# A change to a kernel

A Trainium2 kernel in raw Bass. Each change is traced through the code before it is run; then its result is given, and at the end why.

## The inputs

From the reference program:

~~~python
kernel_name = 'mk_rec_standalone_d1_rec_r8_7a23cd'
~~~

The reference program's inputs, by name, type and shape:

~~~text
r_dense_inputs: float32 [2048, 13]
r_sparse_inputs: int32 [2048, 26]
L0_rec_emb_tables: float32 [26, 12500, 64]
L0_rec_bot_W0: float32 [13, 512]
L0_rec_bot_b0: float32 [512]
L0_rec_bot_g0: float32 [512]
L0_rec_bot_beta0: float32 [512]
L0_rec_bot_W1: float32 [512, 256]
L0_rec_bot_b1: float32 [256]
L0_rec_bot_g1: float32 [256]
L0_rec_bot_beta1: float32 [256]
L0_rec_bot_W2: float32 [256, 64]
L0_rec_bot_b2: float32 [64]
L0_rec_bot_g2: float32 [64]
L0_rec_bot_beta2: float32 [64]
L0_rec_top_W0: float32 [415, 512]
L0_rec_top_b0: float32 [512]
L0_rec_top_g0: float32 [512]
L0_rec_top_beta0: float32 [512]
L0_rec_top_W1: float32 [512, 256]
L0_rec_top_b1: float32 [256]
L0_rec_top_g1: float32 [256]
L0_rec_top_beta1: float32 [256]
L0_rec_top_W2: float32 [256, 1]
L0_rec_top_b2: float32 [1]
L0_rec_top_g2: float32 [1]
L0_rec_top_beta2: float32 [1]
~~~

## The kernel

This version passes the check below. Parts that the changes do not touch are left out, as marked.

~~~python
from contextlib import ExitStack
import concourse.bass as bass
from concourse import mybir
F32 = mybir.dt.float32
F32R = mybir.dt.float32r
I32 = mybir.dt.int32
U32 = mybir.dt.uint32
ALU = mybir.AluOpType
ACT = mybir.ActivationFunctionType
P = 128
B = 2048
NF = 26
V = NF + 1
D = 64
VOCAB = 12500
DENSE = 13
H0, H1 = 512, 256
K0, K1 = H0 // P, H1 // P
EPS = 1e-5
QUAD = 32
NQ = P // QUAD
ZC = 7
UNIT = P // 2
PARTS = B // (2 * UNIT)
SLOTS = 3
# ... lines 26 to 32 stand in the diff
GROUPS = -(-TP // GROUP)
RX = UNIT // NQ
ZM = NF
CHUNK = 512
CHUNKS = B // CHUNK
LB = CHUNK // P
LROW = QUAD // LB
PW = NF
SP_SLOT = SLOTS - 1
SP_PAIR = TP - 1
SP_LAST = 2
SP_SETS = LOOPS + SP_LAST
SP_BATCH = 16
SP_ORDER = (("part", 0, 0, 128),
            ("last", 0, 0, 96),
            ("part", 1, 0, 128),
            ("last", 0, 96, 128),
            ("part", 2, 0, 128),
            ("last", 1, 0, 64),
            ("part", 3, 0, 128),
            ("last", 1, 64, 128),
            ("part", 4, 0, 128))
FIRST_COLS = slice(0, SLOTS * PW)
LATER_COLS = slice(SLOTS * PW, PARTS * PW)
PARAMS = {}
for _net in ("bot", "top"):
    for _layer, _w in ((0, K0), (1, K1), (2, 1)):
# ... lines 60 to 63 left out
def group_pairs(g):
    return range(g * GROUP, min((g + 1) * GROUP, TP))
def quadrant_columns(q, c0=0, c1=ZC):
    return range(q + NQ * c0, min(q + NQ * c1, NF), NQ)
def group_tiles(k0, k1):
    return k0 // 2, (k1 + 1) // 2
def rec_program(nc, idx, sp_idx, table, dense_t, params, identity, bw0, bw1, bw2, tw0x, twx, tw1, out):
    ctx = ExitStack()
    with ctx:
# ... lines 73 to 76 left out
        def sem(name):
            return ctx.enter_context(nc.semaphore(name))
        idx_raw = sb("idx_raw", [P, PARTS * PW], I32)
        idx_neg = sb("idx_neg", [P, PARTS * PW])
        idx_wrapped = sb("idx_wrapped", [P, PARTS * PW])
        idx_clamped = sb("idx_clamped", [P, (PARTS + SLOTS) * PW])
        table_base = sb("table_base", [P, PW], I32)
        stage = sb("stage", [P, SLOTS, PW], U32)
# ... lines 85 to 88 left out
        emb_sp = sb("emb_sp", [P, SP_LAST, D])
        emb = sb("emb", [P, SLOTS, TP, 2, D])
        emb_last = emb[:, LAST_SLOT, :, :, :].rearrange("p k h d -> p (k h d)").rearrange(
            "p (h k d) -> p h k d", h=2, k=TP)
        TT = sb("TT", [P, UNIT, V])
        TT_last = sb("TT_last", [D, UNIT, QUAD])
        Zs = sb("Zs", [P, ZC, 2 * UNIT])
        x_all = sb("x_all", [P, B])
        h0_part = sb("h0_part", [P, K0, 2 * UNIT])
        hidden0 = {"hi": sb("hidden0_hi", [P, K0, B], F32R), "lo": sb("hidden0_lo", [P, K0, B], F32R)}
# ... lines 99 to 101 left out
        ident = sb("ident", [P, P])
        bw0_sb = sb("bw0_sb", [DENSE, H0])
        w1_sb = {"bot": sb("bw1_sb", [P, K0, H1]), "top": sb("tw1_sb", [P, K0, H1])}
        w1_scaled = {"hi": sb("w1_hi", [P, K0, H1], F32R), "lo": sb("w1_lo", [P, K0, H1], F32R)}
        bw2_sb = sb("bw2_sb", [P, K1, 2 * D])
        w2_scaled = sb("w2_scaled", [P, K1, 2 * D])
        tw0_sb = sb("tw0_sb", [P, ZC, H0])
        twx_sb = sb("twx_sb", [P, H0])
        stats = {("bot", 0): sb("stats_b0", [P, K0, CHUNKS, 6]), ("bot", 1): sb("stats_b1", [P, K1, CHUNKS, 6]),
                 ("bot", 2): sb("stats_b2", [P, 1, CHUNKS, 6]), ("top", 0): sb("stats_t0", [P, K0, LAST, 6]),
                 ("top", 1): sb("stats_t1", [P, K1, CHUNKS, 6])}
        norm = {key: sb("norm_%s%d" % key, [P, 10, K0]) for key in
                [(n, l) for n in ("bot", "top") for l in range(3)]}
        moments = {key: sb("moments_%s%d" % key, [P, K0, 2]) for key in stats}
        merged = sb("merged", [P, K0, 9])
# ... lines 117 to 120 left out
        tw2_col = sb("tw2_col", [P, K1, LB * QUAD])
# ... lines 122 to 131 left out
        tr_bank = [ps("tr_bank%d" % k, [P, GROUP * P]) for k in range(2)]
        z_bank = [ps("z_bank%d" % k, [P, 512]) for k in range(2)]
        l0_bank = [ps("l0_bank%d" % k, [P, 512]) for k in range(K0)]
        last_tr_bank = [[tr_bank[0], tr_bank[1], z_bank[1]], [tr_bank[0], tr_bank[1], tr_bank[0]]]
        last_z_bank = [z_bank[0], [z_bank[1], z_bank[0], z_bank[1]]]
        out_bank = [bank[:, :] for bank in l0_bank]
        small = tr_bank[1]
        h0_block = [z_bank[0], z_bank[1]]
# ... lines 140 to 152 left out
        landed = [[sem("landed%d_%d" % (s, g)) for g in range(GROUPS)] for s in range(SLOTS)]
        sp_idx_loaded = sem("sp_idx_loaded")
        sp_step = sem("sp_step")
        sp_rows_ready = sem("sp_rows_ready")
        landed_sp_part = sem("landed_sp_part")
        landed_sp_last = [sem("landed_sp_last%d" % k) for k in range(SP_LAST)]
        landed_last = [[sem("landed_last%d_%d" % (h, g)) for g in range(len(LAST_GROUPS[h]))] for h in range(2)]
        transposed = sem("transposed")
        tt_written = sem("tt_written")
        tt_x_written = sem("tt_x_written")
        z_started = sem("z_started")
        z_done = sem("z_done")
        z_taken_v = sem("z_taken_v")
        z_taken_a = sem("z_taken_a")
        l0_done = sem("l0_done")
# ... lines 168 to 174 stand in the diff
        last_transposed = sem("last_transposed")
        last_tt_v = sem("last_tt_v")
        last_tt_a = sem("last_tt_a")
        last_z_done = sem("last_z_done")
        last_taken_v = sem("last_taken_v")
        last_taken_a = sem("last_taken_a")
        last_l0 = sem("last_l0")
        last_relu = sem("last_relu")
        last_hi = sem("last_hi")
        last_lo = sem("last_lo")
        earlier_stats = sem("earlier_stats")
# ... lines 186 to 205 left out
        def p_col(net, what, layer):
            at, width = PARAMS[net, what, layer]
            return par[:, at:at + width]
        def layer_width(net, layer):
            return PARAMS[net, "b", layer][1]
        def take_z(copy, bank, h, quadrants):
            for j in quadrants:
                src = bank[QUAD * j:QUAD * j + V, 0:RX * ZM].rearrange("p (x m) -> p x m", m=ZM)
                for q in range(NQ):
                    m = quadrant_columns(q)
                    dst = Zs[QUAD * q:QUAD * q + V, 0:len(m), :].rearrange(
                        "p c (h x j) -> p h x j c", h=2, j=NQ)[:, h, :, j, :]
                    last = copy(dst, src[:, :, m[0]:m[-1] + 1:NQ])
            return last
        def take_last(copy, g, quadrants):
            c0, c1 = group_tiles(*LAST_GROUPS[1][g])
            m0, m1 = NQ * c0, min(NQ * c1, NF)
            rows = m1 + 1
            for j in quadrants:
                z = Z_BATCHES[g]
                src = last_z_bank[1][g][QUAD * j:QUAD * j + rows, 0:RX * z * (m1 - m0)].rearrange(
                    "p (x b m) -> p x b m", b=z, m=m1 - m0)[:, :, j % z, :]
                for q in range(NQ):
# ... lines 229 to 231 left out
                    dst = Zs[QUAD * q:QUAD * q + rows, c0:c0 + len(m), :].rearrange(
                        "p c (h x j) -> p h x j c", h=2, j=NQ)[:, 1, :, j, :]
                    last = copy(dst, src[:, :, m[0] - m0:m[-1] + 1 - m0:NQ])
            return last
        def last_T(h):
            return TT_last[:, :, :] if h else TT[0:D, :, :]
        def last_blocks(h, g):
            k0, k1 = LAST_GROUPS[h][g]
            return [(k, min(k + 2, k1)) for k in range(k0, k1, 2)]
        def last_tt(copy, h, g, f):
            nb, n0 = len(last_blocks(h, g)), 1 + 2 * LAST_GROUPS[h][g][0]
            src = last_tr_bank[h][g][f * D:(f + 1) * D, 0:nb * P].rearrange("p (j e b) -> p j e b", j=nb, e=2)
            if n0 + 2 == V:
                return copy(last_T(h)[:, :, n0:n0 + 2].rearrange("p b e -> p e b"), src[:, 0, :, :])
            dst = last_T(h)[:, :, n0:n0 + 4 * nb].rearrange("p b (j n) -> p j n b", n=4)
            return copy(dst[:, :, 2 * f:2 * f + 2, :], src)
        def last_columns(h):
            return slice(LAST * 2 * UNIT + h * UNIT, LAST * 2 * UNIT + (h + 1) * UNIT)
        def act_copy(dst, src):
            return nc.scalar.activation(dst, src, ACT.Copy)
        block = ctx.enter_context(nc.Block())
        @block.sync
        def _(sp):
# ... lines 255 to 261 left out
            for dup in range(2):
                sp.dma_start(bw2_sb[:, :, dup * D:(dup + 1) * D],
                             bw2.rearrange("(k p) n -> p k n", p=P)).then_inc(bw1_loaded, 16)
            sp.dma_start(ident[:, :], identity).then_inc(ident_loaded, 16)
            sp.dma_start(tw0_sb[:, :, :], tw0x).then_inc(top_loaded, 16)
            sp.dma_start(twx_sb[:, :], twx).then_inc(top_loaded, 16)
# ... lines 268 to 270 left out
            for kind, n, p0, p1 in SP_ORDER:
                if kind == "part":
                    sp.wait_ge(slot_open, n * SLOTS + SP_SLOT + 1)
                for at in range(p0, p1, SP_BATCH):
                    row_set = n if kind == "part" else LOOPS + n
                    sp.load(regs, sp_rows[row_set:row_set + 1, at:at + SP_BATCH])
                    for p, reg in enumerate(regs, at):
                        row = sp.snap(reg, min_val=0, max_val=NF * VOCAB - 1)
                        if kind == "part":
                            sp.dma_start(emb[p:p + 1, SP_SLOT, SP_PAIR, 0, :],
                                         table[bass.ds(row, 1), :]).then_inc(landed_sp_part, 16)
                        else:
                            sp.dma_start(emb_sp[p:p + 1, n, :],
                                         table[bass.ds(row, 1), :]).then_inc(landed_sp_last[n], 16)
# ... lines 285 to 288 left out
        def _(pool):
# ... lines 290 to 292 left out
            with pool.Fori(0, LOOPS) as it:
                for s in range(SLOTS):
                    pool.wait_ge(slot_open, it * SLOTS + (s + 1))
                    pool.sem_inc(part_started, 1)
                    for k in range(TP):
                        for h in range(2):
                            if (s, k, h) == (SP_SLOT, SP_PAIR, 0):
                                continue
                            col = 2 * k + h
                            pool.indirect_dma_start(
                                out=emb[:, s, k, h, :], out_offset=None, in_=table,
                                in_offset=bass.IndirectOffsetOnAxis(ap=stage[:, s, col:col + 1], axis=0),
                            ).then_inc(landed[s][k // GROUP], 16)
            pool.wait_ge(slot_open, PARTS)
            pool.sem_inc(part_started, 1)
            for h in range(2):
                for g, (k0, k1) in enumerate(LAST_GROUPS[h]):
                    for k in range(k0, k1):
# ... lines 311 to 313 left out
                        pool.indirect_dma_start(
                            out=emb_last[:, h, k, :], out_offset=None, in_=table,
                            in_offset=bass.IndirectOffsetOnAxis(ap=stage[:, LAST_SLOT, col:col + 1], axis=0),
                        ).then_inc(landed_last[h][g], 16)
            for n, o in enumerate((0, 2, 1, 3)):
                pool.wait_ge(last_hi, n + 1)
                part = slice(LAST * 2 * UNIT, B)
                pool.tensor_tensor(hidden0["lo"][:, o, part], h0_part[:, o, :], hidden0["hi"][:, o, part],
                                   ALU.subtract).then_inc(last_lo, 1)
        @block.tensor
        def _(pe):
            def keep_clock(n, bank):
                for _ in range(n):
                    nc.tensor.matmul(bank[:, :], idle_operand[:, 0:P], idle_operand[:, :], start=True, stop=True)
# ... lines 328 to 331 left out
            def fold_shift(net, weights, layer, width):
# ... lines 333 to 335 left out
                for o in range(width):
                    for k in range(kn):
                        mm = nc.tensor.matmul(small[:, o:o + 1], weights[:, k, o * P:(o + 1) * P],
                                              shift[:, k:k + 1], start=(k == 0), stop=(k == kn - 1))
                mm.then_inc(fold_done[net, layer], 1)
            def layer1(net):
                order = [(0, scaled_v, 1), (2, scaled_a, 1), (1, scaled_v, 2), (3, scaled_a, 2)]
                pe.wait_ge(h0_lo[net], CHUNKS * K0 if net == "bot" else LAST * K0)
                for ch in range(CHUNKS):
                    if net == "top" and ch == CHUNKS - 1:
                        pe.wait_ge(last_lo, K0)
                    if ch == 1:
                        pe.wait_ge(shift_summed[net], K0)
# ... lines 349 to 352 left out
                    for o in range(K1):
                        bank = layer_out(net, 1, ch * K1 + o)
                        for n, (k, scaled, count) in enumerate(order):
                            if ch == 0 and o == 0:
                                pe.wait_ge(scaled[net, 0], count)
                            for part in ("hi", "lo"):
                                nc.tensor.matmul(bank, w1_scaled["hi"][:, k, o * P:(o + 1) * P],
                                                 hidden0[part][:, k, ch * CHUNK:(ch + 1) * CHUNK],
                                                 start=(n == 0 and part == "hi"), stop=False)
                        for n, (k, _, _) in enumerate(order):
                            if ch == 0 and o == 0:
                                pe.wait_ge(w1_lo[net], n + 1)
                            mm = nc.tensor.matmul(bank, w1_scaled["lo"][:, k, o * P:(o + 1) * P],
                                                  hidden0["hi"][:, k, ch * CHUNK:(ch + 1) * CHUNK],
                                                  start=False, stop=(n == K0 - 1))
                        mm.then_inc(mm_done[net, 1], 1)
            pe.wait_ge(bottom_loaded, 48)
            for ch in range(CHUNKS):
                for o in range(K0):
                    bank = layer_out("bot", 0, ch * K0 + o)
                    nc.tensor.matmul(bank, bw0_sb[:, o * P:(o + 1) * P], dense_sb[:, ch * CHUNK:(ch + 1) * CHUNK],
                                     start=True, stop=True).then_inc(mm_done["bot", 0], 1)
            pe.wait_ge(bw1_loaded, 48)
            pe.wait_ge(relu_done["bot", 0], CHUNKS * K0)
            layer1("bot")
            pe.wait_ge(bias_ready["bot", 0], 1)
            fold_shift("bot", bw2_sb, 1, 1)
            pe.wait_ge(scaled_v["bot", 1], 1)
            pe.wait_ge(relu_done["bot", 1], CHUNKS * K1)
            for ch in range(CHUNKS):
                bank = layer_out("bot", 2, ch)
                for k in range(K1):
                    mm = nc.tensor.matmul(bank, w2_scaled[:, k, :], hidden1[:, k, ch * CHUNK:(ch + 1) * CHUNK],
                                          start=(k == 0), stop=(k == K1 - 1))
                mm.then_inc(mm_done["bot", 2], 1)
            pe.wait_ge(bias_ready["bot", 1], 1)
# ... lines 389 to 433 stand in the diff
                pe.wait_ge(landed_last[h][g], (k1 - k0 - by_sp) * 16)
                for k in range(by_sp):
                    pe.wait_ge(landed_sp_last[k], P * 16)
                for c, (k, k_end) in enumerate(last_blocks(h, g)):
                    source = emb_sp if h == 0 and k < SP_LAST else emb_last[:, h, :, :]
                    tr = nc.tensor.transpose(last_tr_bank[h][g][0:(k_end - k) * D, c * P:(c + 1) * P],
# ... lines 440 to 445 stand in the diff
                        one = last_T(0)[:, x * NQ + j, :]
                        mm = nc.tensor.matmul(last_z_bank[0][QUAD * j:QUAD * j + V, x * ZM:(x + 1) * ZM],
                                              one, one[:, 1:V], start=True, stop=True)
                mm.then_inc(last_z_done, 1)
            def last_z_group(g):
                first = len(LAST_GROUPS[0])
                pe.wait_ge(last_tt_v, first + g + 1)
                if g < len(LAST_GROUPS[1]) - 1:
                    pe.wait_ge(last_tt_a, first - 1 + g + 1)
                c0, c1 = group_tiles(*LAST_GROUPS[1][g])
                m0, m1 = NQ * c0, min(NQ * c1, NF)
                z = Z_BATCHES[g]
                w = z * (m1 - m0)
                for x in range(RX):
                    for j in range(0, NQ, z):
                        some = last_T(1)[:, x * NQ + j:x * NQ + j + z, :]
                        mm = nc.tensor.matmul(last_z_bank[1][g][QUAD * j:QUAD * (j + z), x * w:(x + 1) * w],
                                              some.rearrange("p b n -> p (b n)"), some[:, :, m0 + 1:m1 + 1],
                                              start=True, stop=True)
                mm.then_inc(last_z_done, 1)
            def last_layer0(c, blocks=range(K0)):
                part = slice(LAST * 2 * UNIT, B)
                for o in blocks:
                    cols = slice(o * P, (o + 1) * P)
                    if c < 0:
                        mm = nc.tensor.matmul(l0_bank[o][:, 0:2 * UNIT], twx_sb[:, cols], x_all[:, part],
                                              start=True, stop=False)
                    else:
                        mm = nc.tensor.matmul(l0_bank[o][:, 0:2 * UNIT], tw0_sb[:, c, cols], Zs[:, c, :],
                                              start=False, stop=(c == ZC - 1))
                    if c == ZC - 1:
                        mm.then_inc(last_l0, 1)
# ... lines 478 to 514 stand in the diff
            pe.wait_ge(scaled_v["top", 1], 1)
            pe.wait_ge(relu_done["top", 1], CHUNKS * K1)
            for k in range(K1):
                for j in range(LB):
                    for q in range(NQ):
                        first = (q * LB + j) * P
                        mm = nc.tensor.matmul(out_bank[0][QUAD * q:QUAD * (q + 1), 0:P],
                                              tw2_col[:, k, j * QUAD:(j + 1) * QUAD], hidden1[:, k, first:first + P],
                                              start=(k == 0 and j == 0), stop=(k == K1 - 1 and j == LB - 1))
                if k == 0:
                    pe.wait_ge(scaled_v["top", 1], 2)
                    pe.wait_ge(bias_ready["top", 0], 1)
# ... lines 527 to 530 left out
            mm.then_inc(logits_done, 1)
            keep_clock(3, z_bank[0])
# ... lines 533 to 540 left out
        def _(act):
            def relu_blocks(net, layer, blocks, dest, bias):
                for n, (o, ch) in enumerate(blocks):
                    act.wait_ge(mm_done[net, layer], n + 1)
                    nc.scalar.activation(dest[:, o, ch * CHUNK:(ch + 1) * CHUNK], out_bank[n % len(out_bank)],
                                         ACT.Relu, bias=bias[:, o:o + 1]).then_inc(relu_done[net, layer], 1)
            def std(net, layer, var, ready, count):
                act.wait_ge(ready, count)
                nc.scalar.activation(norm[net, layer][:, 1, 0:layer_width(net, layer)], var, ACT.Sqrt,
                                     bias=eps_col[:, :]).then_inc(std_ready[net, layer], 1)
            def layer_std(net, layer):
                std(net, layer, moments[net, layer][:, 0:layer_width(net, layer), 1], bn_step[net, layer], 1)
            def layer1(net):
                layer_std(net, 0)
                act.wait_ge(scale_ready[net, 0], 1)
                for k in range(K0 // 2, K0):
                    nc.scalar.activation(w1_scaled["hi"][:, k, :], w1_sb[net][:, k, :], ACT.Copy,
                                         scale=norm[net, 0][:, 8, k:k + 1]).then_inc(scaled_a[net, 0], 1)
                if net == "top":
                    for o in (0, 2, 1, 3):
                        nc.scalar.activation(hidden0["hi"][:, o, LAST * 2 * UNIT:B], h0_part[:, o, :],
                                             ACT.Copy).then_inc(last_hi, 1)
# ... lines 563 to 565 left out
            for n in range(CHUNKS * K0):
                ch, o = divmod(n, K0)
                bank, bias = out_bank[n % len(out_bank)], p_col("bot", "b", 0)[:, o:o + 1]
                act.wait_ge(mm_done["bot", 0], n + 1)
                nc.scalar.activation(hidden0["hi"][:, o, ch * CHUNK:(ch + 1) * CHUNK], bank, ACT.Relu,
                                     bias=bias).then_inc(h0_hi, 1)
                if n >= 2:
                    act.wait_ge(h0_lo["bot"], n - 1)
                nc.scalar.activation(h0_block[n % 2][:, :], bank, ACT.Relu,
                                     bias=bias).then_inc(relu_done["bot", 0], 1)
            act.wait_ge(bw1_loaded, 48)
            layer1("bot")
            layer_std("bot", 1)
            act.wait_ge(bias_ready["bot", 1], 1)
            relu_blocks("bot", 2, [(0, ch) for ch in range(CHUNKS)], x_all[:, :].rearrange("p (a b) -> p a b", a=1),
                        bias2["bot"])
            layer_std("bot", 2)
            act.wait_ge(coef_ready["bot", 2], 1)
            nc.scalar.activation(x_all[:, :], x_all[:, :], ACT.Identity, scale=norm["bot", 2][:, 8, 0:1],
# ... lines 585 to 621 stand in the diff
            last_take(0)
            last_upper(1, 1)
            last_take(1)
            last_take(2)
            for n, o in enumerate((0, 2, 1, 3)):
                act.wait_ge(last_l0, n + 1)
                nc.scalar.activation(h0_part[:, o, :], l0_bank[o][:, 0:2 * UNIT], ACT.Relu,
                                     bias=p_col("top", "b", 0)[:, o:o + 1]).then_inc(last_relu, 1)
            act.wait_ge(last_relu, K0)
            act.wait_ge(top_loaded, 48)
            layer1("top")
            layer_std("top", 1)
            act.wait_ge(logits_done, 1)
            act.wait_ge(bias_ready["top", 1], 1)
            nc.scalar.activation(logits[:, :], out_bank[0][:, 0:P], ACT.Relu, bias=bias2["top"][:, :],
# ... lines 637 to 639 left out
            nc.scalar.activation(logit_sq[:, :], logits[:, :], ACT.Square, bias=neg_mean[:, :],
# ... lines 641 to 643 left out
            nc.scalar.activation(prob[:, :], logits[:, :], ACT.Sigmoid,
                                 scale=norm["top", 2][:, 8, 0:1],
                                 bias=norm["top", 2][:, 9, 0:1]).then_inc(prob_ready, 1)
        @block.vector
        def _(dve):
# ... lines 649 to 655 left out
            def block_stats(net, layer, blocks, src):
                for n, (o, ch) in enumerate(blocks):
                    dve.wait_ge(relu_done[net, layer], n + 1)
                    last = nc.vector.bn_stats(stats[net, layer][:, o, ch, :],
                                              src[:, o, ch * CHUNK:(ch + 1) * CHUNK])
                last.then_inc(stats_done[net, layer], 1)
                dve.wait_ge(stats_done[net, layer], 1)
            def scale_of(net, layer, step):
# ... lines 664 to 667 left out
                nc.vector.tensor_tensor(v[:, 3, 0:w], v[:, 2, 0:w], p_col(net, "g", layer), ALU.mult)
# ... lines 669 to 674 left out
            def aggregate(net, layer, blocks):
                for k in blocks:
                    tuples = (merged[:, k, :] if (net, layer) == ("top", 0)
                              else stats[net, layer][:, k, :, :].rearrange("p a b -> p (a b)"))
                    last = nc.vector.bn_aggr(moments[net, layer][:, k, :], tuples)
                return last
            def coefficients(net, layer, scale_weights=None, blocks=None):
# ... lines 682 to 691 left out
                nc.vector.tensor_tensor(v[:, 9, 0:w], p_col(net, "beta", layer), v[:, 7, 0:w],
                                        ALU.subtract).then_inc(coef_ready[net, layer], 1)
            def layer1(net, blocks=None):
                def scale_w1():
                    for k in range(K0 // 2):
                        nc.vector.tensor_scalar_mul(w1_scaled["hi"][:, k, :], w1_sb[net][:, k, :],
                                                    norm[net, 0][:, 8, k:k + 1]).then_inc(scaled_v[net, 0], 1)
                    for k, hi, count in ((0, scaled_v, 1), (2, scaled_a, 1), (1, scaled_v, 2), (3, scaled_a, 2)):
                        dve.wait_ge(hi[net, 0], count)
                        nc.vector.scalar_tensor_tensor(
                            out=w1_scaled["lo"][:, k, :], in0=w1_sb[net][:, k, :], scalar=norm[net, 0][:, 8, k:k + 1],
                            in1=w1_scaled["hi"][:, k, :], op0=ALU.mult, op1=ALU.subtract).then_inc(w1_lo[net], 1)
# ... lines 704 to 708 left out
                for k in range(1, K0):
# ... lines 710 to 713 left out
                nc.vector.tensor_tensor(bias1[net][:, :], small[:, 0:K1], p_col(net, "b", 1),
                                        ALU.add).then_inc(bias_ready[net, 0], 1)
                block_stats(net, 1, [(o, ch) for ch in range(CHUNKS) for o in range(K1)], hidden1)
            def make_rows(step, cols):
                step(nc.vector.tensor_scalar(idx_neg[:, cols], idx_raw[:, cols], 0.0, float(VOCAB),
                                             ALU.is_lt, ALU.mult))
                step(nc.vector.tensor_tensor(idx_wrapped[:, cols], idx_raw[:, cols], idx_neg[:, cols], ALU.add))
                step(nc.vector.tensor_scalar(idx_clamped[:, cols], idx_wrapped[:, cols], 0.0, float(VOCAB - 1),
                                             ALU.max, ALU.min))
            def stage_part(s, cols):
                nc.vector.tensor_tensor(stage[:, s, :], idx_clamped[:, cols], table_base[:, :],
                                        ALU.add).then_inc(slot_open, 1)
# ... lines 726 to 729 left out
            for s in range(SLOTS):
                stage_part(s, slice(s * PW, (s + 1) * PW))
# ... lines 732 to 739 left out
            nc.vector.memset(Zs[:, :, :], 0.0).then_inc(cleared, 1)
            nc.vector.memset(TT_last[:, :, :], 0.0).then_inc(cleared, 1)
            nc.vector.memset(idx_clamped[:, PARTS * PW:(PARTS + SLOTS) * PW], 0.0).then_inc(consts_ready, 1)
# ... lines 743 to 749 left out
            for n in range(CHUNKS * K0):
                ch, o = divmod(n, K0)
                dve.wait_ge(relu_done["bot", 0], n + 1)
                nc.vector.bn_stats(stats["bot", 0][:, o, ch, :], h0_block[n % 2][:, :])
                dve.wait_ge(h0_hi, n + 1)
                cols = slice(ch * CHUNK, (ch + 1) * CHUNK)
                nc.vector.tensor_tensor(hidden0["lo"][:, o, cols], h0_block[n % 2][:, :],
                                        hidden0["hi"][:, o, cols], ALU.subtract).then_inc(h0_lo["bot"], 1)
            dve.wait_ge(h0_lo["bot"], CHUNKS * K0)
            dve.wait_ge(bw1_loaded, 48)
            layer1("bot")
            coefficients("bot", 1)
            for k in range(K1):
                last = nc.vector.tensor_scalar_mul(w2_scaled[:, k, :], bw2_sb[:, k, :], norm["bot", 1][:, 8, k:k + 1])
            last.then_inc(scaled_v["bot", 1], 1)
            dve.wait_ge(fold_done["bot", 1], 1)
            nc.vector.tensor_tensor(bias2["bot"][:, :], small[:, 0:1], p_col("bot", "b", 2),
                                    ALU.add).then_inc(bias_ready["bot", 1], 1)
# ... lines 768 to 802 stand in the diff
            last_take(0)
            dve.wait_ge(top0_stats, LAST * K0)
            nc.vector.memset(merged[:, :, 0:1], float(LAST * 2 * UNIT))
            for o in range(K0):
                last = nc.vector.bn_aggr(merged[:, o, 1:3],
                                         stats["top", 0][:, o, :, :].rearrange("p a b -> p (a b)"))
            last.then_inc(earlier_stats, 1)
            dve.wait_ge(earlier_stats, 1)
# ... lines 811 to 818 stand in the diff
                nc.vector.bn_stats(merged[:, o, 3:9], h0_part[:, o, :]).then_inc(top0_stats, 1)
            dve.wait_ge(earlier_stats, 2)
            dve.wait_ge(top0_stats, PARTS * K0)
            layer1("top")
            def scale_w2():
                for k in range(K1):
                    last = nc.vector.tensor_scalar(tw2_col[:, k, 0:LB * QUAD:QUAD + LROW], ones[:, 0:LB],
                                                   p_col("top", "W", 2)[:, k:k + 1],
                                                   norm["top", 1][:, 8, k:k + 1], ALU.mult, ALU.mult)
                last.then_inc(scaled_v["top", 1], 1)
            coefficients("top", 1, scale_w2)
            dve.wait_ge(coef_ready["top", 1], 1)
            nc.vector.tensor_tensor(shift_w2[:, :], norm["top", 1][:, 9, 0:K1], p_col("top", "W", 2),
                                    ALU.mult).then_inc(scaled_v["top", 1], 1)
            dve.wait_ge(fold_done["top", 1], 1)
            nc.vector.tensor_tensor(bias2["top"][:, :], small[:, 8:9], p_col("top", "b", 2),
# ... lines 835 to 840 left out
            nc.vector.tensor_scalar_add(v[:, 0, 0:1], out_bank[2][:, 0:1], EPS).then_inc(bn_step["top", 2], 1)
            scale_of("top", 2, chain(bn_step["top", 2], 1))
            nc.vector.tensor_scalar(v[:, 9, 0:1], neg_mean[:, :], v[:, 8, 0:1], p_col("top", "beta", 2),
                                    ALU.mult, ALU.add).then_inc(coef_ready["top", 2], 1)
def kernel(**inputs):
# ... lines 846 to 851 left out
    def columns(vec):
        return vec.reshape(-1, P).T
    dense_t = get("r_dense_inputs").T
    idx = get("r_sparse_inputs").reshape(PARTS, 2, UNIT, TP, 2)
    idx = idx.transpose(4, 2, 0, 3, 1).reshape(P, PARTS * PW)
    params = np.zeros((P, NPARAM), np.float32)
    for (net, what, layer), (at, width) in PARAMS.items():
# ... lines 859 to 861 left out
        params[:, at:at + width] = columns(vec)
# ... lines 863 to 865 left out
    twx[0:D] = w0[0:D]
    tw0x = np.zeros((P, ZC, H0), np.float32)
    for row, (n, m) in enumerate(zip(*np.triu_indices(V, k=1))):
        first, second = (0, n) if m == NF else (n + 1, m)
        c, q = divmod(second, NQ)
        tw0x[QUAD * q + first, c] = w0[D + row]
    cols = idx.reshape(UNIT * 2, PARTS, TP, 2)
    sets = ([(it * SLOTS + SP_SLOT, SP_PAIR) for it in range(LOOPS)] + [(LAST, k) for k in range(SP_LAST)])
    sp_idx = np.stack([np.stack([cols[:, part, k, 0], (2 * k + np.arange(P) // UNIT) * VOCAB]) for part, k in sets])
    arrays = {
        "idx": np.ascontiguousarray(idx),
        "sp_idx": np.ascontiguousarray(sp_idx.astype(np.int32)),
        "table": get("L0_rec_emb_tables").reshape(NF * VOCAB, D),
# ... lines 879 to 890 left out
~~~

## The check

Each version is built for the chip and then run in the instruction-level simulator with its race detector on. The run must end, and the outputs must be finite and agree with the reference within bounds. A version can fail by a data race, a semaphore race, a deadlock, NaN or inf, wrong values, a read of memory that it has not written, or a refusal by the build. The simulator fills memory that was never written with NaN and refuses most reads of bytes that still belong to an earlier tile.

## Change 1, to the kernel above

~~~diff
--- before.py
+++ after.py
@@ -26,7 +26,7 @@
 LOOPS = (PARTS - 1) // SLOTS
 LAST = PARTS - 1
 LAST_SLOT = LAST % SLOTS
-Z_BATCHES = (2, 2, 4)
+Z_BATCHES = (1, 1, 2)
 LAST_GROUPS = (((0, 8), (8, 12), (12, 13)), ((0, 6), (6, 12), (12, 13)))
 TP = NF // 2
 GROUP = 4
@@ -168,7 +168,7 @@
         l0_relu = sem("l0_relu")
         top0_stats = sem("top0_stats")
         h0_hi = sem("h0_hi")
-        h0_f32 = sem("h0_f32")
+        h0_hi_top = sem("h0_hi_top")
         h0_lo = {net: sem("h0_lo_" + net) for net in ("bot", "top")}
         w1_lo = {net: sem("w1_lo_" + net) for net in ("bot", "top")}
         shift_summed = {net: sem("shift_summed_" + net) for net in ("bot", "top")}
@@ -389,45 +389,6 @@
             pe.wait_ge(ident_loaded, 16)
             pe.wait_ge(top_loaded, 48)
             pe.wait_ge(cleared, 2)
-            with pe.Fori(0, LOOPS) as it:
-                for s in range(SLOTS):
-                    i = it * SLOTS + s
-                    for g in range(GROUPS):
-                        pairs = group_pairs(g)
-                        by_sp = 1 if s == SP_SLOT and SP_PAIR in pairs else 0
-                        pe.wait_ge(landed[s][g], (it + 1) * ((len(pairs) * 2 - by_sp) * 16))
-                        if by_sp:
-                            pe.wait_ge(landed_sp_part, (it + 1) * (P * 16))
-                        if g >= 2:
-                            pe.wait_ge(tt_written, i * GROUPS + (g - 1))
-                        for c, k in enumerate(pairs):
-                            tr = nc.tensor.transpose(tr_bank[g % 2][:, c * P:(c + 1) * P],
-                                                     emb[:, s, k, :, :].rearrange("p h d -> p (h d)"),
-                                                     ident[:, :])
-                        tr.then_inc(transposed, 1)
-                    pe.wait_ge(tt_written, (i + 1) * GROUPS)
-                    pe.wait_ge(tt_x_written, i + 1)
-                    pe.sem_inc(z_started, 1)
-                    for h in range(2):
-                        bank = z_bank[h]
-                        for x in range(RX):
-                            for j in range(NQ):
-                                one = TT[h * D:(h + 1) * D, x * NQ + j, :]
-                                mm = nc.tensor.matmul(bank[QUAD * j:QUAD * j + V, x * ZM:(x + 1) * ZM],
-                                                      one, one[:, 1:V], start=True, stop=True)
-                        mm.then_inc(z_done, 1)
-                    keep_clock(7, tr_bank[0])
-                    pe.wait_ge(z_taken_v, (i + 1) * 2)
-                    pe.wait_ge(z_taken_a, (i + 1) * 2)
-                    for o in range(K0):
-                        acc = l0_bank[o][:, 0:2 * UNIT]
-                        cols = slice(o * P, (o + 1) * P)
-                        nc.tensor.matmul(acc, twx_sb[:, cols], x_all[:, bass.ds(i * (2 * UNIT), 2 * UNIT)],
-                                         start=True, stop=False)
-                        for c in range(ZC):
-                            mm = nc.tensor.matmul(acc, tw0_sb[:, c, cols], Zs[:, c, :],
-                                                  start=False, stop=(c == ZC - 1))
-                        mm.then_inc(l0_done, 1)
             def last_transposes(h, g):
                 k0, k1 = LAST_GROUPS[h][g]
                 by_sp = SP_LAST if (h, g) == (0, 0) else 0
@@ -440,6 +401,52 @@
                                              source[:, k:k_end, :].rearrange("p k d -> p (k d)"),
                                              ident[:, :])
                 tr.then_inc(last_transposed, 1)
+            def part(i, it, s, next_is_last=False):
+                for g in range(GROUPS):
+                    pairs = group_pairs(g)
+                    by_sp = 1 if s == SP_SLOT and SP_PAIR in pairs else 0
+                    pe.wait_ge(landed[s][g], (it + 1) * ((len(pairs) * 2 - by_sp) * 16))
+                    if by_sp:
+                        pe.wait_ge(landed_sp_part, (it + 1) * (P * 16))
+                    if g >= 2:
+                        pe.wait_ge(tt_written, i * GROUPS + (g - 1))
+                    for c, k in enumerate(pairs):
+                        tr = nc.tensor.transpose(tr_bank[g % 2][:, c * P:(c + 1) * P],
+                                                 emb[:, s, k, :, :].rearrange("p h d -> p (h d)"),
+                                                 ident[:, :])
+                    tr.then_inc(transposed, 1)
+                pe.wait_ge(tt_written, (i + 1) * GROUPS)
+                pe.wait_ge(tt_x_written, i + 1)
+                pe.sem_inc(z_started, 1)
+                for h in range(2):
+                    bank = z_bank[h]
+                    for x in range(RX):
+                        for j in range(NQ):
+                            one = TT[h * D:(h + 1) * D, x * NQ + j, :]
+                            mm = nc.tensor.matmul(bank[QUAD * j:QUAD * j + V, x * ZM:(x + 1) * ZM],
+                                                  one, one[:, 1:V], start=True, stop=True)
+                    mm.then_inc(z_done, 1)
+                keep_clock(7, tr_bank[0])
+                if next_is_last:
+                    last_transposes(0, 0)
+                pe.wait_ge(z_taken_v, (i + 1) * 2)
+                pe.wait_ge(z_taken_a, (i + 1) * 2)
+                for o in range(K0):
+                    acc = l0_bank[o][:, 0:2 * UNIT]
+                    cols = slice(o * P, (o + 1) * P)
+                    nc.tensor.matmul(acc, twx_sb[:, cols], x_all[:, bass.ds(i * (2 * UNIT), 2 * UNIT)],
+                                     start=True, stop=False)
+                    for c in range(ZC):
+                        mm = nc.tensor.matmul(acc, tw0_sb[:, c, cols], Zs[:, c, :],
+                                              start=False, stop=(c == ZC - 1))
+                    mm.then_inc(l0_done, 1)
+                    if next_is_last and o in (1, 2):
+                        last_transposes(0, o)
+            with pe.Fori(0, LOOPS - 1) as it:
+                for s in range(SLOTS):
+                    part(it * SLOTS + s, it, s)
+            for s in range(SLOTS):
+                part(LAST - SLOTS + s, LOOPS - 1, s, next_is_last=(s == SLOTS - 1))
             def last_z_first():
                 for x in range(RX):
                     for j in range(NQ):
@@ -478,37 +485,33 @@
             def last_taken(n):
                 pe.wait_ge(last_taken_v, n)
                 pe.wait_ge(last_taken_a, n)
-            for g in range(len(LAST_GROUPS[0])):
-                last_transposes(0, g)
-            keep_clock(7, z_bank[0])
             pe.wait_ge(last_tt_v, len(LAST_GROUPS[0]))
             pe.wait_ge(last_tt_a, len(LAST_GROUPS[0]) - 1)
             pe.wait_ge(tt_x_written, PARTS)
             last_z_first()
             pe.wait_ge(l0_relu, LAST * K0)
+            pe.wait_ge(h0_lo["top"], LAST * K0)
             last_layer0(-1)
             keep_clock(2, tr_bank[1])
             last_transposes(1, 0)
-            keep_clock(10, tr_bank[1])
+            keep_clock(5, tr_bank[1])
             last_z_group(0)
             keep_clock(8, tr_bank[1])
             last_taken(1)
             last_taken(2)
-            last_layer0(0)
-            last_layer0(1)
+            for c in range(3):
+                last_layer0(c)
             last_transposes(1, 1)
-            last_layer0(2)
-            keep_clock(1, tr_bank[0])
+            last_transposes(1, 2)
+            keep_clock(2, z_bank[0])
             last_z_group(1)
-            last_transposes(1, 2)
-            keep_clock(7, tr_bank[1])
+            last_z_group(2)
+            keep_clock(4, tr_bank[1])
             last_taken(3)
-            last_layer0(3)
-            last_z_group(2)
-            last_layer0(4)
-            last_layer0(5)
+            for c in range(3, ZC - 1):
+                last_layer0(c)
             last_taken(4)
-            last_layer0(6, (0, 2, 1, 3))
+            last_layer0(ZC - 1, (0, 2, 1, 3))
             keep_clock(11, z_bank[0])
             layer1("top")
             keep_clock(16, z_bank[0])
@@ -585,37 +588,44 @@
                                  bias=norm["bot", 2][:, 9, 0:1]).then_inc(x_ready, 1)
             act.wait_ge(x_ready, 1)
             act.wait_ge(cleared, 2)
-            with act.Fori(0, LOOPS) as it:
-                for s in range(SLOTS):
-                    i = it * SLOTS + s
-                    for h in range(2):
-                        half = slice(h * D, (h + 1) * D)
-                        last = nc.scalar.activation(TT[half, :, 0:1].rearrange("p b v -> p (b v)"),
-                                                    x_all[half, bass.ds(i * (2 * UNIT) + h * UNIT, UNIT)],
-                                                    ACT.Copy)
-                    last.then_inc(tt_x_written, 1)
-                    for h in range(2):
-                        act.wait_ge(z_done, i * 2 + (h + 1))
-                        take_z(act_copy, z_bank[h], h, (2, 3)).then_inc(z_taken_a, 1)
-                    for o in range(K0):
-                        act.wait_ge(l0_done, i * K0 + (o + 1))
-                        nc.scalar.activation(h0_part[:, o, :], l0_bank[o][:, 0:2 * UNIT], ACT.Relu,
-                                             bias=p_col("top", "b", 0)[:, o:o + 1]).then_inc(h0_f32, 1)
-                        nc.scalar.activation(hidden0["hi"][:, o, bass.ds(i * (2 * UNIT), 2 * UNIT)],
-                                             l0_bank[o][:, 0:2 * UNIT], ACT.Relu,
-                                             bias=p_col("top", "b", 0)[:, o:o + 1]).then_inc(l0_relu, 1)
-            for h in range(2):
-                last = nc.scalar.activation(last_T(h)[:, :, 0:1].rearrange("p b v -> p (b v)"),
-                                            x_all[0:D, last_columns(h)], ACT.Copy)
-            last.then_inc(tt_x_written, 1)
+            def write_last_x():
+                for h in range(2):
+                    last = nc.scalar.activation(last_T(h)[:, :, 0:1].rearrange("p b v -> p (b v)"),
+                                                x_all[0:D, last_columns(h)], ACT.Copy)
+                last.then_inc(tt_x_written, 1)
             def last_upper(h, g):
                 act.wait_ge(last_transposed, h * len(LAST_GROUPS[0]) + g + 1)
                 last_tt(act_copy, h, g, 1).then_inc(last_tt_a, 1)
+            def part(i, next_is_last=False):
+                for h in range(2):
+                    half = slice(h * D, (h + 1) * D)
+                    last = nc.scalar.activation(TT[half, :, 0:1].rearrange("p b v -> p (b v)"),
+                                                x_all[half, bass.ds(i * (2 * UNIT) + h * UNIT, UNIT)],
+                                                ACT.Copy)
+                last.then_inc(tt_x_written, 1)
+                for h in range(2):
+                    act.wait_ge(z_done, i * 2 + (h + 1))
+                    take_z(act_copy, z_bank[h], h, (2, 3)).then_inc(z_taken_a, 1)
+                if next_is_last:
+                    write_last_x()
+                    last_upper(0, 0)
+                for o in range(K0):
+                    act.wait_ge(l0_done, i * K0 + (o + 1))
+                    nc.scalar.activation(hidden0["hi"][:, o, bass.ds(i * (2 * UNIT), 2 * UNIT)],
+                                         l0_bank[o][:, 0:2 * UNIT], ACT.Relu,
+                                         bias=p_col("top", "b", 0)[:, o:o + 1]).then_inc(h0_hi_top, 1)
+                    nc.scalar.activation(l0_bank[o][:, 0:2 * UNIT], l0_bank[o][:, 0:2 * UNIT], ACT.Relu,
+                                         bias=p_col("top", "b", 0)[:, o:o + 1]).then_inc(l0_relu, 1)
+                    if next_is_last and o == 1:
+                        last_upper(0, 1)
+            with act.Fori(0, LOOPS - 1) as it:
+                for s in range(SLOTS):
+                    part(it * SLOTS + s)
+            for s in range(SLOTS):
+                part(LAST - SLOTS + s, next_is_last=(s == SLOTS - 1))
             def last_take(g):
                 act.wait_ge(last_z_done, 2 + g)
                 take_last(act_copy, g, (2, 3)).then_inc(last_taken_a, 1)
-            last_upper(0, 0)
-            last_upper(0, 1)
             act.wait_ge(last_z_done, 1)
             take_z(act_copy, last_z_bank[0], 0, (2, 3)).then_inc(last_taken_a, 1)
             last_upper(1, 0)
@@ -768,35 +778,41 @@
             block_stats("bot", 2, [(0, ch) for ch in range(CHUNKS)], x_all[:, :].rearrange("p (a b) -> p a b", a=1))
             coefficients("bot", 2)
             dve.wait_ge(cleared, 2)
-            with dve.Fori(0, LOOPS) as it:
-                for s in range(SLOTS):
-                    i = it * SLOTS + s
-                    for g in range(GROUPS):
-                        n0, w = 1 + 2 * group_pairs(g)[0], 2 * len(group_pairs(g))
-                        dve.wait_ge(transposed, i * GROUPS + (g + 1))
-                        nc.vector.tensor_copy(
-                            TT[:, :, n0:n0 + w].rearrange("p b n -> p n b"),
-                            tr_bank[g % 2][:, 0:w * UNIT].rearrange("p (n b) -> p n b", n=w),
-                        ).then_inc(tt_written, 1)
-                    stage_part(s, bass.ds((i + SLOTS) * PW, PW))
-                    for h in range(2):
-                        dve.wait_ge(z_done, i * 2 + (h + 1))
-                        take_z(nc.vector.tensor_copy, z_bank[h], h, (0, 1)).then_inc(z_taken_v, 1)
-                    for o in range(K0):
-                        dve.wait_ge(l0_relu, i * K0 + (o + 1))
-                        nc.vector.bn_stats(stats["top", 0][:, o, bass.ds(i, 1), :].rearrange("p a b -> p (a b)"),
-                                           h0_part[:, o, :]).then_inc(top0_stats, 1)
-                        part = bass.ds(i * (2 * UNIT), 2 * UNIT)
-                        nc.vector.tensor_tensor(hidden0["lo"][:, o, part], h0_part[:, o, :],
-                                                hidden0["hi"][:, o, part], ALU.subtract).then_inc(h0_lo["top"], 1)
             def last_lower(h, g):
                 dve.wait_ge(last_transposed, h * len(LAST_GROUPS[0]) + g + 1)
                 last_tt(nc.vector.tensor_copy, h, g, 0).then_inc(last_tt_v, 1)
+            def part(i, s, next_is_last=False):
+                for g in range(GROUPS):
+                    n0, w = 1 + 2 * group_pairs(g)[0], 2 * len(group_pairs(g))
+                    dve.wait_ge(transposed, i * GROUPS + (g + 1))
+                    nc.vector.tensor_copy(
+                        TT[:, :, n0:n0 + w].rearrange("p b n -> p n b"),
+                        tr_bank[g % 2][:, 0:w * UNIT].rearrange("p (n b) -> p n b", n=w),
+                    ).then_inc(tt_written, 1)
+                stage_part(s, bass.ds((i + SLOTS) * PW, PW))
+                for h in range(2):
+                    dve.wait_ge(z_done, i * 2 + (h + 1))
+                    take_z(nc.vector.tensor_copy, z_bank[h], h, (0, 1)).then_inc(z_taken_v, 1)
+                if next_is_last:
+                    last_lower(0, 0)
+                for o in range(K0):
+                    dve.wait_ge(h0_hi_top, i * K0 + (o + 1))
+                    dve.wait_ge(l0_relu, i * K0 + (o + 1))
+                    nc.vector.bn_stats(stats["top", 0][:, o, bass.ds(i, 1), :].rearrange("p a b -> p (a b)"),
+                                       l0_bank[o][:, 0:2 * UNIT]).then_inc(top0_stats, 1)
+                    columns = bass.ds(i * (2 * UNIT), 2 * UNIT)
+                    nc.vector.tensor_tensor(hidden0["lo"][:, o, columns], l0_bank[o][:, 0:2 * UNIT],
+                                            hidden0["hi"][:, o, columns], ALU.subtract).then_inc(h0_lo["top"], 1)
+                    if next_is_last and o in (1, 2):
+                        last_lower(0, o)
+            with dve.Fori(0, LOOPS - 1) as it:
+                for s in range(SLOTS):
+                    part(it * SLOTS + s, s)
+            for s in range(SLOTS):
+                part(LAST - SLOTS + s, s, next_is_last=(s == SLOTS - 1))
             def last_take(g):
                 dve.wait_ge(last_z_done, 2 + g)
                 take_last(nc.vector.tensor_copy, g, (0, 1)).then_inc(last_taken_v, 1)
-            for g in range(len(LAST_GROUPS[0])):
-                last_lower(0, g)
             dve.wait_ge(last_z_done, 1)
             take_z(nc.vector.tensor_copy, last_z_bank[0], 0, (0, 1)).then_inc(last_taken_v, 1)
             last_lower(1, 0)
@@ -811,8 +827,8 @@
             nc.vector.tensor_scalar_mul(merged[:, :, 2:3], merged[:, :, 2:3],
                                         float(LAST * 2 * UNIT)).then_inc(earlier_stats, 1)
             last_lower(1, 1)
+            last_lower(1, 2)
             last_take(1)
-            last_lower(1, 2)
             last_take(2)
             for n, o in enumerate((0, 2, 1, 3)):
                 dve.wait_ge(last_relu, n + 1)
~~~

### Trace

1. The hunks, in order.
- `Z_BATCHES` (2,2,4) becomes (1,1,2): matmul shapes and column strides in `z_bank` for the last half part.
- Semaphore `h0_f32` is replaced by `h0_hi_top`.
- PE: the loop body becomes `part`, with `Fori(0, LOOPS - 1)` plus three static parts. `last_transposes(0, g)` moves into part 14.
- PE tail: a new `h0_lo["top"]` wait. `last_transposes(1, 2)` moves before `last_z_group(1)`, and the fillers and `last_layer0` calls are reordered.
- ACT: the same split. The fp32 relu goes in place into `l0_bank[o]` instead of `h0_part`, and the last x columns and uppers move into part 14.
- DVE: the same split. It reads `l0_bank[o]`, and its last lowers move into part 14.
- DVE tail: `last_lower(1, 2)` moves before `last_take(1)`.

2. Constants: PARTS=16, LOOPS=5, LAST=15, LAST_SLOT=0, GROUPS=4, RX=16. Loop trips are it=0..3, i=0..11. The static parts are i=12,13,14 with it=4, s=0,1,2. The wait `landed[s][g], (it + 1) * ...` is 5 times the per-part count at the end, as the pool's five trips supply. `landed_sp_part` reaches 5*2048 at i=14. Counts agree.

3. Are the batched shapes right? Group 0 is pairs (0,6): c 0..3, m 0..12, z=1, w=12, so 192 columns, and output partitions 32j to 32j+32. Group 1 has m 12..24, also 192 columns. Group 2 has m 24..26, z=2, w=4, so 64 columns and outputs 0:64 and 64:128. `take_last` uses `b=z` and `j % z`, so j=3 reads partitions 96.. at b=1, the diagonal block. Every matmul has `start=True` and nothing accumulates. Shapes close.

4. Can the in-place relu race? ACT writes `hidden0["hi"]` from `l0_bank[o]`, then relu back into the same bank, an fp32 write, legal in PSUM. The second instruction reads and overwrites in place what the first read, with no wait between the two. DVE waits `h0_hi_top` and `l0_relu` at i*4+o+1, then reads the bank. ACT has moved to bank o+1, so no bank is shared.

5. Can PE overwrite `l0_bank` before DVE has read it? For part i+1, PE waits `tt_written, (i + 2) * GROUPS` and `z_taken_v`. DVE increments these after its `tensor_tensor` reads of part i, in its FIFO order. For the last part, `pe.wait_ge(h0_lo["top"], LAST * K0)` is 60 = 15*4, before `last_layer0(-1)`. That line closes it.

6. Part 14 on PE. `last_transposes(0, 0)` writes `tr_bank[0]`; its reader was ordered by `tt_written` 60. It reads `emb_sp` and `emb` slot 0 after `landed_last[0][0]` at 96 and 2048 on each SP semaphore. Does the pool get there? It waits `slot_open` 16 = 3 + 13, given by DVE in part 12 after the slot-0 transposes. Part 14 does not hold it back. `last_transposes(0, 1)` uses `tr_bank[1]`, free since `tt_written` 60. `last_transposes(0, 2)` uses `z_bank[1]` after `z_taken_v` and `z_taken_a` at 30.

7. Is there a cycle in part 14? ACT gives `z_taken_a` 30 before `write_last_x` and `last_upper(0, 0)` (wait 1). PE gives `last_transposed` 1 before its `z_taken` wait. ACT's `last_upper(0, 1)` at o=1 waits 2, which PE gives right after `l0_done` of o=1. DVE's lowers at o=1 and 2 wait 2 and 3, which PE gives without waiting for DVE's o work. No cycle. `TT[0:D]` is overwritten only after `z_done` 30. Lowers read quadrants 0,1 and uppers 2,3 of a bank, so there is no collision.

8. PE tail, up to group 0. `last_z_first` waits `last_tt_v` 3, `last_tt_a` 2 and `tt_x_written` 16. `last_transposes(1, 0)` writes `tr_bank[0]`, already drained. `last_z_group(0)` waits v 4, a 3 and writes `z_bank[1]`, whose (0,2) read is finished at v 3. Its stationary operand is `last_T(1)[:, x * NQ + j:..., :]`, all 32 columns of `TT_last`. The next writers of `TT_last` are the copies for (1,1), which wait `last_transposed` 5. PE posts that after group 0's matmuls, and matmuls complete in program order. Closed.

9. Next in PE order: `last_transposes(1, 1)` gives 5, `last_transposes(1, 2)` gives 6, then `keep_clock(2, z_bank[0])`, `last_z_group(1)`, `last_z_group(2)`. Banks first: `tr_bank[0]` for (1,2) was drained at v 4, a 3. `z_bank[0]` was drained by `last_taken(1)`, `z_bank[1]` by `last_taken(2)`. Banks close.

10. Do group 1's reads of `TT_last` stay clear of the copy for (1,2)? `last_z_group(1)` waits `last_tt_v, first + g + 1` = 5 and `last_tt_a` = 4. DVE's 5 comes from `last_lower(1, 1)`; its 6 comes from `last_lower(1, 2)`. The latter has n0 = 1 + 24 = 25 and writes `last_T(1)[:, :, n0:n0 + 2]`, columns 25 and 26 of all 64 units. Its only wait is `last_transposed` 6, which PE has posted before group 1 starts.

11. Which columns does group 1 read? The moving side is `some[:, :, m0 + 1:m1 + 1]`, columns 13..24, clear. The stationary side is `some.rearrange("p b n -> p (b n)")` with `some = last_T(1)[:, x * NQ + j:x * NQ + j + z, :]`, columns 0..31, so 25 and 26 are in it. PE reads them for all 64 units across 16*4 matmuls, while DVE may be writing them. The wait at 5 does not cover the write, and DVE waits on nothing after group 1.

12. Does timing or another wait order the pair? ACT's `last_upper(1, 1)` supplies a 4 and says nothing of DVE's second copy. The wait for v 6 is in `last_z_group(2)`, after group 1's reads. The filler is two matmuls on PE and orders no DVE write. DVE starts (1,2) right after (1,1), about when PE is released, so an overlap is likely too. Before the change, `last_transposes(1, 2)` came after `last_z_group(1)`, so `last_transposed` 6 ordered the write behind the reads; the reorder removes that edge.

13. Does the value matter? Columns 25 and 26 as stationary give output rows 25, 26 of each quadrant, while `take_last` for group 1 reads rows = m1+1 = 25, rows 0..24. The result is unaffected, but the accesses to the same SBUF bytes are unordered, which the race detector is there to report.

14. The remaining tail: `last_take(1)` and `last_take(2)` wait `last_z_done` 3 and 4, posted in order. `last_layer0` c 3..5 follows `last_taken(3)`, c 6 follows `last_taken(4)`. DVE's `last_lower(1, 2)` before `last_take(1)` needs only `last_transposed` 6, already posted. No deadlock.

15. Weighing: buffers, banks and counts close elsewhere. One missing edge is present on every schedule: PE's stationary read of `TT_last` columns 25..26 in `last_z_group(1)` against DVE's write in `last_lower(1, 2)`. Numbers should be right, so the forecast is failure by a data race in SBUF.

Verdict before the run: it fails with a data race (chance of passing: 7 in 100).

### Result

The version failed with a data race.

~~~text
RaceCondition: Single-core race (core 0)
READ(TT_last) without proper synchronization with prior op WRITE(TT_last) which is DVE instruction #573, but this READ is only synchronized with DVE instructions through #572.
Prior Instruction I-9926 : DVE TensorCopy wait:S[last_transposed]>=6 out=[dt.float32@TT_last_set+25:[[2048, 64], [1, 2], [32, 64]]] in=[dt.float32@tr_bank0_set:[[512, 64], [1, 128]]]  update:S[last_tt_v]++1
Current Instruction I-8316 :  PE Matmult wait:S[last_tt_a]>=4 out=[dt.float32@z_bank0_set:[[512, 32], [1, 12]]] in=[dt.float32@TT_last_set+13:[[2048, 64], [1, 12]], dt.float32@TT_last_set:[[2048, 64], [1, 32]]] start_tensor_calc=True stop_tensor_calc=True tile_size=(64, 32) tile_position=(0, 0) 
~~~

## Trying a fix

Steps 10 and 11 found it: I-8316 is a `last_z_group(1)` matmul with all 32 `TT_last` columns stationary; DVE #573, I-9926, writes columns 25 and 26. The wait at 5 reaches #572 only; group 1 must wait for 6, which keeps the reordered transposes.

~~~diff
--- before.py
+++ after.py
@@ -457,5 +457,5 @@
             def last_z_group(g):
                 first = len(LAST_GROUPS[0])
-                pe.wait_ge(last_tt_v, first + g + 1)
+                pe.wait_ge(last_tt_v, first + (len(LAST_GROUPS[1]) if g else 1))
                 if g < len(LAST_GROUPS[1]) - 1:
                     pe.wait_ge(last_tt_a, first - 1 + g + 1)
~~~

Groups 1 and 2 now wait `last_tt_v` 6, so both DVE writes precede their reads; group 0 keeps 4, and its reads precede `last_transposed` 5. The new risk is a deadlock, but `last_lower(1, 2)` needs only `last_transposed` 6, posted before group 1, and stands before `last_take(1)`. The remaining banks and counts close. A second fault later in the tail remains possible, since the first message ended the run. Chance of passing: 90 in 100.

The patched version passed the check.

The run confirms that group 1's reads now follow both DVE copies and that no deadlock results; it was not run on a chip. The patch cures the fault with a real wait and keeps the moved part-14 work and the new PE and DVE order. It gives up the overlap of group 1 with the (1, 2) copy. Putting `last_transposes(1, 2)` back after `last_z_group(1)` would also order the pair, but would undo that line.

## Why change 1 failed

The rule that decides: a read and a write of the same bytes by two engines must be ordered, in either direction, whether or not the value read is used. Before the change, PE's own order protected these lines: `last_transposes(1, 2)` stood after `last_z_group(1)`.

By the code a chip would keep its numbers, since the late columns reach output rows that group 1's `take_last` does not read.

The trace in hindsight. The forecast before the change's run was right and by the real cause. Steps 10 to 12 decided it, and they hold. Recounted: 60, 30, 96, 16 = 3 + 13, 2048 and the 5/6 thresholds hold. The "likely" overlap in step 12 was a guess about timing and is not needed. The patched version keeps the in-place relu and the moved last-part work, so the simulator accepts what steps 4 to 7 traced; that settles nothing about the chip. Step 13's claim of unaffected values rests on the 25 rows that `take_last` reads; the failing run stopped at the race and did not test it.

To carry over. When a producer's trigger is moved ahead of a consumer that waits for an earlier count, list every column the consumer's operands read, padding and not-yet-needed columns of the stationary operand included, and compare them with what the later producer writes. Where they meet, the read must be ordered before or after that write.
